# A change to a kernel

A Trainium2 kernel in raw Bass. Each change is traced through the code before it is run; then its result is given, and at the end why.

## The inputs

The reference program's inputs, by name, type and shape:

~~~text
x: float32 [8, 128, 128]
ctx_1024: float32 [8, 77, 128]
mask_BxS2_bk0: bool [8, 77]
L0_xattn_ln_x_w: float32 [128]
L0_xattn_ln_x_b: float32 [128]
L0_xattn_ln_l_w: float32 [128]
L0_xattn_ln_l_b: float32 [128]
L0_xattn_Wq: float32 [128, 512]
L0_xattn_Wkv: float32 [128, 1024]
L0_xattn_q_scale: float32 [64]
L0_xattn_k_scale: float32 [64]
L0_xattn_Wo: float32 [512, 128]
L0_xattn_ln_o_w: float32 [128]
L0_xattn_ln_o_b: float32 [128]
L0_ffn_gate_w: float32 [8, 128]
L0_ffn_w1: float32 [8, 512, 128]
L0_ffn_w2: float32 [8, 128, 512]
L0_ffn_w3: float32 [8, 512, 128]
L1_xattn_Wq: float32 [128, 1024]
L1_xattn_Wk: float32 [128, 1024]
L1_xattn_Wv: float32 [128, 1024]
L1_xattn_Wo: float32 [1024, 128]
L1_ffn_w_gate: float32 [384, 128]
L1_ffn_w_up: float32 [384, 128]
L1_ffn_w_down: float32 [128, 384]
~~~

## The kernel

This version passes the check below. Parts that the changes do not touch are left out, as marked.

~~~python
from contextlib import ExitStack
import numpy as np
import concourse.bass as bass
from concourse import mybir
F32 = mybir.dt.float32
F32R = mybir.dt.float32r
BF16 = mybir.dt.bfloat16
I32 = mybir.dt.int32
U8 = mybir.dt.uint8
ALU = mybir.AluOpType
ACT = mybir.ActivationFunctionType
AX = mybir.AxisListType
NB, P, D = 8, 128, 128
TOK = NB * P
CR = 77
CTX = NB * CR
HALF = TOK // 2
CHALF = CTX // 2
H0, H1, DH = 8, 16, 64
C0, C1 = H0 * DH // P, H1 * DH // P
KEYS0 = P + CR
NE, FF = 8, 512
# ... lines 23 to 25 left out
CQ = FFQ // P
QBLK = 32
YCOL = 512 - D
LN_EPS = 1e-5
L2_EPS2 = 1e-24
NEG = 1e30
MAGIC = 1.5 * 2.0 ** 23
QMAX = 32767.0
RSQRT_SEED = float(0x5F3759DF)
def two_layer_kernel(nc, a, out):
    ctx = ExitStack()
    with ctx:
        def sb(name, shape, dt=F32):
            return ctx.enter_context(nc.sbuf_tensor(name, shape, dt))
        def sem(name):
            return ctx.enter_context(nc.semaphore(name))
        ps = ctx.enter_context(nc.psum_tensor("ps", [P, 8, 512], F32))
        x = sb("x", [P, NB, D])
        xn = sb("xn", [P, NB, D])
        cn = sb("cn", [P, NB, D])
        feat = sb("feat", [P, 2, TOK + CTX], F32R)
        kt1 = sb("kt1", [P, C1, CTX])
        qk = sb("qk", [P, 8, TOK])
        kc = sb("kc", [P, C0, CTX])
        vv = sb("vv", [P, 16, 512])
        sq = sb("sq", [P, 4, 512])
        wraw = [sb(f"wraw{i}", [P, 1536]) for i in range(2)]
        wsp = [sb(f"wsp{i}", [P, 2, 1536], F32R) for i in range(2)]
        kv1w = sb("kv1w", [P, 2, 2048], F32R)
# ... lines 55 to 57 left out
        qst = sb("qst", [P, C1, P])
        kst = sb("kst", [P, C0 * KEYS0])
        ident = sb("ident", [P, P])
        lno = sb("lno", [P, 2, D])
# ... lines 62 to 68 left out
        st = sb("st", [P, 16, 6])
        mv = sb("mv", [P, 16, 2])
        var = sb("var", [P, 16])
        rstd = sb("rstd", [P, 16])
        nmr = sb("nmr", [P, NB])
        nt = sb("nt", [P, 192])
        rn = sb("rn", [P, 192])
        rqst = sb("rqst", [P, H0])
        mx = sb("mx", [P, H1])
# ... lines 78 to 82 left out
        magic = sb("magic", [P, 4])
        xf = x[:].rearrange("p b d -> p (b d)")
        xnf = xn[:].rearrange("p b d -> p (b d)")
        cnf = cn[:].rearrange("p b d -> p (b d)")
        ktf = kt1[:].rearrange("p c k -> p (c k)")
        featf = ktf[:, 0:TOK + CTX]
        qkf = qk[:].rearrange("p c k -> p (c k)")
        kcf = kc[:].rearrange("p c k -> p (c k)")
        vvf = vv[:].rearrange("p c k -> p (c k)")
# ... lines 92 to 98 stand in the diff
        hid = qkf[:, 1024:2048].rearrange("p (s n) -> p s n", s=2)
        ytmp = qkf[:, 2048:3072].rearrange("p (s n) -> p s n", s=2)
        yacc = qkf[:, 3072:4096]
        wteb = qkf[:, 4096:5120]
        hidsp = kv1w[:].rearrange("p s n -> p (s n)")[:, 0:2048].rearrange("p (a s n) -> p a s n", a=2, s=2)
        NQ = CQ * TOK
        upb, gab, sgb, prb = qkf[:, 0:NQ], qkf[:, NQ:2 * NQ], vvf[:, 0:NQ], vvf[:, NQ:2 * NQ]
        SX, IX, SU, IU, SG, IG, SG2, IG2, SO, IO, UX = range(1, 12)
        rkhi, rklo = feat[0:H0, 0, :], feat[0:H0, 1, :]
        hselr = wsp[1][0:H0, 0, 0:C0 * P]
        wo0 = sqf[:, C1 * D:(C1 + C0) * D].rearrange("p (c d) -> p c d", c=C0)
        wqn = kcf[:, 0:3 * CQ * D].rearrange("p (c d) -> p c d", d=D)
        rt = kcf[:, 3 * CQ * D:3 * CQ * D + 12 * NB * NE].rearrange("p (k n) -> p k n", n=NB * NE)
        hsel = pt[0:H0, 0, :]
        wqs = kcf[:, 2048:2048 + 9 * CQ * D // QBLK].rearrange("p (k n) -> p k n", k=3)
# ... lines 114 to 116 left out
        loads = {}
        def load_sem(name):
            loads[name] = sem("ld_" + name)
# ... lines 120 to 127 left out
        ac = sem("act_chain")
        s_norm1, s_cnorm1 = sem("latents_normed"), sem("ctx_normed")
# ... lines 130 to 146 left out
        s_st0 = sem("qk_staged0")
        s_s0, s_nb0, s_ex0 = sem("scores0"), sem("bias0"), sem("probs0")
        s_mx0 = sem("max0")
# ... lines 150 to 155 stand in the diff
        s_xn, s_xt, s_xhi, s_xlo = sem("x_normed"), sem("xt_psum"), sem("xt_hi"), sem("xt_lo")
        s_gw, s_lg, s_rex, s_rin = sem("gate_split"), sem("logits"), sem("route_exp"), sem("route_in")
        s_wte = sem("token_weights")
# ... lines 159 to 162 left out
        s_yt, s_ya = sem("y_weighted"), sem("y_added")
        s_msub = sem("moe_split_hi")
        s_yT = sem("moe_out_tok")
        s_wq, s_wqt, s_wqhi, s_wqf, s_wqlo = (sem("wq_dequant"), sem("wqT_psum"), sem("wqT_hi"), sem("wqT_f32"),
                                              sem("wqT_lo"))
        s_q1w = sem("q1w_split")
        s_q1, s_q1a, s_q1d = sem("q1_psum"), sem("q1_sb_act"), sem("q1_sb_dve")
        s_st1, s_s1, s_mx1, s_sub1 = sem("qk_staged1"), sem("scores1"), sem("max1"), sem("shifted1")
# ... lines 171 to 177 left out
        s_x4, s_xqt, s_xsc = sem("x4_normed"), sem("x4T_psum"), sem("x4_scale")
        s_xqm, s_xqhi, s_xqlo = sem("x_ints_magic"), sem("x_ints_hi"), sem("x_ints_lo")
        s_ug, s_uge = sem("gate_up_psum"), sem("gate_up_sb")
        s_magic = sem("magic_cols")
# ... lines 182 to 201 left out
        def v_out(t):
            return (s_va if v_on_act(t) else s_vd), sum(v_on_act(u) == v_on_act(t) for u in range(t + 1))
        def v_bank(t):
# ... lines 205 to 210 stand in the diff
            return (part * HALF, HALF) if part < 2 else (TOK + (part - 2) * CHALF, CHALF)
        def kdst(c, part):
            if part < 2:
                return qk[:, C0 + c, part * HALF:(part + 1) * HALF]
            return kc[:, c, (part - 2) * CHALF:(part - 1) * CHALF]
        def tile_cols(t):
            return (t * P, P) if t < NB else (TOK + (t - NB) * CR, CR)
        block = ctx.enter_context(nc.Block())
        @block.sync
        def _(sp):
            def load(dst, src, name):
                sp.dma_start(dst, src).then_inc(loads[name], 16)
# ... lines 223 to 237 left out
            for e in range(2):
                sp.dma_start(wraw[e][:], a["moe"][e]).then_inc(ld_moe[e], 16)
# ... lines 240 to 243 left out
            with sp.Fori(0, NE // 2 - 1) as i:
                for par in range(2):
                    sp.wait_ge(s_msp[par], i * MP + MP)
                    sp.dma_start(wraw[par][:].unsqueeze(1), a["moe"].rearrange("e p n -> p e n")
                                 [:, bass.ds(i * 2 + (2 + par), 1), :]).then_inc(ld_moe[par], 16)
            sp.wait_ge(s_msp[0], NE // 2 * MP)
            load(wraw[0][:, 0:1024], a["W1q"], "q1")
            sp.wait_ge(s_res, 2)
            sp.dma_start(out.rearrange("b t d -> t b d"), xn[:]).then_inc(s_out, 16)
            sp.wait_ge(s_out, 16)
        @block.gpsimd
        def _(pool):
            g = nc.gpsimd
            n = [0]
            def link(ins):
                n[0] += 1
                ins.then_inc(pl, 1)
                pool.wait_ge(pl, n[0])
# ... lines 262 to 267 left out
            g.memset(magic[:, 0:1], MAGIC).then_inc(s_magic, 1)
            g.memset(magic[:, 1:2], -MAGIC).then_inc(s_magic, 1)
            g.memset(magic[:, 2:3], 0.0).then_inc(s_magic, 1)
            pool.wait_ge(loads["mask"], 16)
            g.tensor_scalar(maskb[0:1, :], mask8, -1.0, NEG, ALU.add, ALU.mult).then_inc(s_mask, 1)
            def split(dst, lo_cols, raw, s):
                k, w = lo_cols
                link(g.tensor_copy(dst[:, 0, k:k + w], raw))
                g.tensor_tensor(dst[:, 1, k:k + w], raw, dst[:, 0, k:k + w].bitcast(F32), ALU.subtract).then_inc(s, 1)
            for i, k in enumerate((slice(0, 512), slice(512, 1536))):
                pool.wait_ge(s_w0hi, i + 1)
                g.tensor_tensor(wsp[0][:, 1, k], wraw[0][:, k], wsp[0][:, 0, k].bitcast(F32),
                                ALU.subtract).then_inc(s_w0, 1)
            pool.wait_ge(loads["gate"], 16)
            split(gatesp, (0, NE), gatew[:], s_gw)
            pool.wait_ge(loads["kv1k"], 16)
            split(kv1w, (0, 512), wraw[1][:, 0:512], s_kv1w)
            split(kv1w, (512, 512), wraw[1][:, 512:1024], s_kv1w)
# ... lines 286 to 291 stand in the diff
                if not first:
                    pool.wait_ge(s_s0, b * 2 + (hf - 1))
                g.tensor_copy(qst[:, c, :], qk[:, c, bass.ds(b * P, P)]).then_inc(s_st0, 1)
                g.tensor_copy(kstv0[:, c, 0:P], qk[:, ck, bass.ds(b * P, P)]).then_inc(s_st0, 1)
                g.tensor_copy(kstv0[:, c, P:KEYS0], kc[:, c, bass.ds(b * CR, CR)]).then_inc(s_st0, 1)
# ... lines 297 to 299 left out
                g.tensor_copy(rqst[:, 4 * hf:4 * hf + 4], rn[:, bass.ds(b * H0 + 4 * hf, 4)]).then_inc(s_st0, 1)
# ... lines 301 to 308 left out
            pool.wait_ge(loads["ctxraw"], 16)
# ... lines 310 to 317 left out
            pool.wait_ge(s_ys0, NB)
            def add_expert(e):
                for th in range(2):
                    pool.wait_ge(s_yt, e * 2 + (th + 1))
                    g.tensor_tensor(yacc[:, th * HALF:(th + 1) * HALF], yacc[:, th * HALF:(th + 1) * HALF],
                                    ytmp[:, th, :], ALU.add).then_inc(s_ya, 1)
            for th in range(2):
                g.memset(yacc[:, th * HALF:(th + 1) * HALF], 0.0).then_inc(s_ya, 1)
            with pool.Fori(0, NE // 2 - 1) as i:
                for par in range(2):
                    for j in range(MP):
                        k = slice(j * FF, (j + 1) * FF)
                        pool.wait_ge(s_msub, i * (2 * MP) + (par * MP + j + 1))
                        g.tensor_tensor(wsp[par][:, 1, k], wraw[par][:, k], wsp[par][:, 0, k].bitcast(F32),
                                        ALU.subtract).then_inc(s_msp[par], 1)
                    e = i * 2 + par
                    pool.wait_ge(s_ya, e * 2 + 2)
                    add_expert(e)
# ... lines 336 to 359 stand in the diff
        @block.scalar
        def _(act):
            s = nc.scalar
            def load(dst, src, name):
                act.dma_start(dst, src).then_inc(loads[name], 16)
            load(ident[:], a["ident"], "ident")
# ... lines 366 to 370 left out
            for name, k in (("w0", slice(0, 512)), ("w0kv", slice(512, 1536))):
                act.wait_ge(loads[name], 16)
                s.activation(wsp[0][:, 0, k], wraw[0][:, k], ACT.Copy).then_inc(s_w0hi, 1)
            act.wait_ge(loads["hsel"], 16)
            s.activation(hselr, hsel, ACT.Copy).then_inc(s_hsel, 1)
# ... lines 376 to 381 left out
            for i in range(4):
                k, w = cols(i)
                act.wait_ge(s_ff1, i + 1)
                s.activation(feat[:, 0, k:k + w], featf[:, k:k + w], ACT.Copy).then_inc(s_fhi1, 1)
            nq = nk = 0
            act.wait_ge(s_qks, 1)
            def v_evac(t):
                r = tile_cols(t)[1]
                act.wait_ge(s_pv, t + 1)
                s.activation(vv[0:r, t, :], ps[0:r, v_bank(t), :], ACT.Copy).then_inc(s_va, 1)
# ... lines 392 to 413 left out
            for i in range(4):
                k, w = cols(i)
                act.wait_ge(s_rkp, i + 1)
                s.activation(rkhi[:, k:k + w], ps[0:H0, row_bank(i), 0:w], ACT.Copy).then_inc(s_rkhi, 1)
# ... lines 418 to 424 left out
            def ot_evac0(b):
                act.wait_ge(s_ot0, b + 1)
                s.activation(ot[:, 0:C0, :], ps[:, 7, :], ACT.Copy).then_inc(s_ots0, 1)
            def body0(b, first=False, last=False):
# ... lines 429 to 434 left out
                if not last:
# ... lines 436 to 439 left out
            exps0(0, 0)
            exps0(0, 1)
            body0(0, first=True)
# ... lines 443 to 466 stand in the diff
                if not (isinstance(e, int) and e == 0):
                    act.wait_ge(s_yt, e * 2)
                s.activation(wteb[:, th * HALF:(th + 1) * HALF], ps[:, 6 + th, :], ACT.Copy).then_inc(s_wbs, 1)
            def silu_step(e, i, first=False):
# ... lines 471 to 473 left out
                s.activation(silu[:, i % 2, :], ps[:, i % 2, :], ACT.Silu).then_inc(s_sil, 1)
            def moe(e, first=False, last=False):
                for i in range(8):
# ... lines 477 to 482 left out
                    s.activation(hidsp[:, 0, slot, :], hid[:, slot, :], ACT.Copy).then_inc(s_hhi, 1)
                    if i in (5, 6) and not first:
                        token_weights(e, i - 5)
                    if i == 2 and first:
                        for k in range(2):
                            act.wait_ge(s_rin, k + 1)
                            s.activation(rt[:, 6 + k, :], rt[:, 6 + k, :], ACT.Exp).then_inc(s_rex, 1)
# ... lines 490 to 494 left out
            with act.Fori(1, NE - 1) as e:
                moe(e)
            moe(NE - 1, last=True)
            for i in range(3):
# ... lines 499 to 504 stand in the diff
                act.wait_ge(s_q1, i + 1)
                s.activation(qk[:, c, half * HALF:(half + 1) * HALF], ps[:, 4 + (i // 2) % 2, :], ACT.Copy,
                             scale=DH ** -0.5).then_inc(s_q1a, 1)
            def exps1(b, hf):
                act.wait_ge(s_sub1, b * 2 + (hf + 1))
                v = prv1[:, 8 * hf:8 * hf + 8, 0:CR]
                s.activation(v, v, ACT.Exp).then_inc(s_ex1, 1)
            def pt_evac1(b, g):
# ... lines 513 to 515 left out
                s.activation(pt[0:CR, g % 2, :], ps[0:CR, 4 + g % 2, :], ACT.Copy).then_inc(s_pta1, 1)
            def ot_evac1(b, k):
                act.wait_ge(s_ot1, b * 2 + (k + 1))
                s.activation(ot[:, 4 * k:4 * k + 4, :], ps[:, 4 + k, :], ACT.Copy).then_inc(s_ota1, 1)
            def body1(b, first=False, last=False):
# ... lines 521 to 530 left out
                if not last:
# ... lines 532 to 534 left out
            body1(0, first=True)
            with act.Fori(1, NB - 1) as b:
                body1(b)
# ... lines 538 to 544 stand in the diff
                t = prb[:, i * HALF:(i + 1) * HALF]
                s.activation(t, ps[:, i, :], ACT.Identity, bias=magic[:, 0:1], scale=qs[:, IX:IX + 1])\
                    .then_inc(s_xqm, 1)
# ... lines 548 to 553 stand in the diff
                k = i % (2 * CQ)
                act.wait_ge(s_ug, i + 1)
                s.activation(dst[:, k * HALF:(k + 1) * HALF], ps[:, 2 + i % 4, :], ACT.Copy).then_inc(s_uge, 1)
            def chunk(buf, c):
                return buf[:, c * TOK:(c + 1) * TOK]
# ... lines 559 to 573 left out
        def _(dve):
            v = nc.vector
            n = [0]
            def link(*steps):
                n[0] += 1
                steps[-1].then_inc(dv, 1)
                dve.wait_ge(dv, n[0])
            def rsqrt(y, xx, t):
                link(v.tensor_scalar(t.bitcast(I32), xx.bitcast(I32), 1, None, ALU.logical_shift_right))
                link(v.tensor_scalar(y.bitcast(I32), t.bitcast(I32), -1.0, RSQRT_SEED, ALU.mult, ALU.add))
                for step in range(3):
                    link(v.tensor_tensor(t, y, y, ALU.mult))
                    link(v.scalar_tensor_tensor(out=t, in0=xx, scalar=-0.5, in1=t, op0=ALU.mult, op1=ALU.mult))
                    last = v.scalar_tensor_tensor(out=y, in0=t, scalar=1.5, in1=y, op0=ALU.add, op1=ALU.mult)
# ... lines 588 to 594 stand in the diff
                link(i1)
                for dst, src, rows, k in sets:
                    for t in range(NB):
                        i1 = v.bn_aggr(mv[0:rows, k + t, :], st[0:rows, k + t, :])
                link(i1)
                for dst, src, rows, k in sets:
                    i1 = v.tensor_scalar(var[0:rows, k:k + NB], mv[0:rows, k:k + NB, 1], eps, None, ALU.add)
                link(i1)
                lo, hi = min(k for *_, k in sets), max(k for *_, k in sets) + NB
                link(rsqrt(rstd[:, lo:hi], var[:, lo:hi], nt[:, lo:hi]))
                for dst, src, rows, k in sets:
# ... lines 606 to 612 stand in the diff
            for t in range(NB):
                v.bn_stats(st[:, t, :], x[:, t, :])
            dve.wait_ge(loads["ctx"], 16)
            for t in range(NB):
                i1 = v.bn_stats(st[0:CR, NB + t, :], cn[0:CR, t, :])
            link(i1)
            for t in range(NB):
                v.bn_aggr(mv[:, t, :], st[:, t, :])
                i1 = v.bn_aggr(mv[0:CR, NB + t, :], st[0:CR, NB + t, :])
# ... lines 622 to 625 left out
            v.scalar_tensor_tensor(out=nmr[0:CR, :], in0=mv[0:CR, NB:2 * NB, 0], scalar=-1.0,
                                   in1=rstd[0:CR, NB:2 * NB], op0=ALU.mult, op1=ALU.mult).then_inc(s_nmr, 1)
            for t in range(NB):
                i1 = v.tensor_scalar(xn[:, t, :], x[:, t, :], mv[:, t, 0:1], rstd[:, t:t + 1], ALU.subtract, ALU.mult)
                if t % 4 == 3:
                    i1.then_inc(s_norm1, 1)
            dve.wait_ge(loads["vec"], 16)
            v.scalar_tensor_tensor(out=qks[:], in0=vec[:, 4:5], scalar=8.0, in1=vec[:, 5:6], op0=ALU.mult,
                                   op1=ALU.mult).then_inc(s_qks, 1)
            def feat_affine(i):
# ... lines 636 to 638 left out
                v.tensor_scalar(featf[:, k:k + w], ps[:, i, 0:w], vec[:, wb:wb + 1], vec[:, wb + 1:wb + 2], ALU.mult,
                                ALU.add).then_inc(s_ff1, 1)
            def feat_lo(i):
# ... lines 642 to 644 left out
                v.tensor_tensor(feat[:, 1, k:k + w], featf[:, k:k + w], feat[:, 0, k:k + w].bitcast(F32),
                                ALU.subtract).then_inc(s_flo1, 1)
# ... lines 647 to 655 left out
            for kind, c, part in ORDER:
# ... lines 657 to 660 left out
                if kind == "v" and not v_on_act(c):
                    r = tile_cols(c)[1]
                    dve.wait_ge(s_pv, c + 1)
                    v.tensor_copy(vv[0:r, c, :], ps[0:r, v_bank(c), :]).then_inc(s_vd, 1)
# ... lines 665 to 668 left out
            rsqrt(rn[:], n2, nt[:]).then_inc(s_rn, 1)
            for i in range(4):
                k, w = cols(i)
                dve.wait_ge(s_rkhi, i + 1)
                v.tensor_tensor(rklo[:, k:k + w], ps[0:H0, row_bank(i), 0:w], rkhi[:, k:k + w].bitcast(F32),
                                ALU.subtract).then_inc(s_rkt, 1)
# ... lines 675 to 681 left out
            def smax0(b, hf):
                dve.wait_ge(s_s0, b * 2 + (hf + 1))
                dve.wait_ge(s_st0, b * 8 + (4 * hf + 4))
                v.tensor_reduce(mx[:, 4 * hf:4 * hf + 4].rearrange("p (i j) -> p j i", j=2),
                                ps[:, 2 * hf:2 * hf + 2, 0:2 * KEYS0].rearrange("p j (i k) -> p j i k", i=2),
                                AX.X, ALU.max, negate=True).then_inc(s_mx0, 1)
# ... lines 688 to 695 left out
            def rsum0(b, k):
# ... lines 697 to 699 left out
                v.reciprocal(rsum[:, 4 * k:4 * k + 4], sums[:, 4 * k:4 * k + 4]).then_inc(s_rs0, 1)
            def scale0(b, first=False):
# ... lines 702 to 705 left out
                v.tensor_tensor(cnf[:, 0:512].rearrange("p (h d) -> p h d", h=H0),
                                ps[:, 6, :].rearrange("p (h d) -> p h d", h=H0),
                                rsum[:, 0:H0].unsqueeze(2).to_broadcast([P, H0, DH]), ALU.mult).then_inc(s_on0, 1)
# ... lines 709 to 715 stand in the diff
                pt_evac0(b, 1)
                if not last:
                    smax0(b + 1, 0)
# ... lines 719 to 721 left out
                if not last:
# ... lines 723 to 730 left out
            body0(0, first=True)
            with dve.Fori(1, NB - 1) as b:
                body0(b)
# ... lines 734 to 749 stand in the diff
                return rt[:, i, :].rearrange("p (b e) -> p b e", e=NE)
            def bc(col):
                return col.unsqueeze(2).to_broadcast([P, NB, NE])
# ... lines 753 to 755 left out
            rank_c = rt[:, RANK, :].rearrange("p (b e) -> p b e", e=NE)
            for e in range(NE):
                i1 = v.memset(rank_c[:, :, e], float(NE - e))
# ... lines 759 to 767 left out
            def softmax_in(src, m, e):
                v.tensor_tensor(R(e), R(src), bc(m), ALU.subtract).then_inc(s_rin, 1)
# ... lines 770 to 805 left out
            def weigh(e, th, first=False):
                dve.wait_ge(s_yy, e * 8 + (7 + th))
                dve.wait_ge(s_wbs, e * 2 + (th + 1))
                if not first:
                    dve.wait_ge(s_ya, e * 2 + 2)
                v.tensor_tensor(ytmp[:, th, :], ps[:, 4 + th, :], wteb[:, th * HALF:(th + 1) * HALF],
                                ALU.mult).then_inc(s_yt, 1)
            def stage_weights(e, first=False):
# ... lines 814 to 816 left out
                v.tensor_copy(wtes[:], wtef[:, bass.ds(e * NB, NB)]).then_inc(s_wst, 1)
            def product(e, i, first=False):
                dve.wait_ge(s_u, e * 8 + (i + 1))
                dve.wait_ge(s_sil, e * 8 + (i + 1))
                if not first:
# ... lines 822 to 827 stand in the diff
                    if not (last and i == 7):
                        product(e, i + 1, first and i == 0)
                    if not first and i < 2:
                        weigh(e - 1, i, first=isinstance(e, int) and e == 1)
# ... lines 832 to 837 stand in the diff
                        stage_weights(e)
                    if 2 <= i < 2 + MP and loaded is not None:
                        k = slice((i - 2) * FF, (i - 1) * FF)
                        dve.wait_ge(ld_moe[par], loaded)
                        dve.wait_ge(s_yy, e * 8)
                        v.tensor_copy(wsp[par][:, 0, k], wraw[par][:, k]).then_inc(s_msub, 1)
# ... lines 844 to 888 stand in the diff
                if not (isinstance(b, int) and b == 0):
                    dve.wait_ge(s_on1, b * 2 + (k - 1))
                h = slice(8 * k, 8 * k + 8)
                v.tensor_reduce(sums[:, h], prv1[:, h, 0:CR], AX.X, ALU.add).then_inc(s_sum1, 1)
                dve.wait_ge(s_sum1, b * 2 + (k + 1))
                v.reciprocal(rsum[:, h], sums[:, h]).then_inc(s_rs1, 1)
# ... lines 895 to 903 left out
            def add_y1(b):
                dve.wait_ge(s_y1, b + 1)
                xb = xf[:, bass.ds(b * D, D)]
                v.tensor_tensor(xb, xb, ps[:, 0, YCOL:YCOL + D], ALU.add).then_inc(s_x3, 1)
            def body1(b, first=False, last=False):
# ... lines 909 to 914 left out
                if not last:
                    dve.wait_ge(s_pt1, b * 4 + 4)
                    sub1(b + 1, 1)
                if not first:
# ... lines 919 to 924 stand in the diff
                body1(b)
# ... lines 926 to 933 stand in the diff
            def global_scale(inv, scale, unit=None):
                k = gcount[0]
# ... lines 936 to 939 left out
                link(v.tensor_reduce(q(0), ps[:, 7, 0:P], AX.X, ALU.max))
                link(v.tensor_scalar(scale, q(0), 1.0 / QMAX if unit is None else q(UX), 1e-12, ALU.mult, ALU.max))
                last = v.reciprocal(inv, scale)
                if unit is not None:
                    link(last)
                    last = v.tensor_tensor(inv, inv, unit, ALU.mult)
# ... lines 946 to 949 left out
            v.tensor_reduce(q(0), xnf, AX.X, ALU.max, **v_abs).then_inc(s_am, 1)
            global_scale(q(IX), q(SX)).then_inc(s_xsc, 1)
            dve.wait_ge(s_xsc, 1)
            for i in range(2):
                dve.wait_ge(s_xqhi, i + 1)
                v.scalar_tensor_tensor(out=feat[:, 1, i * HALF:(i + 1) * HALF], in0=prb[:, i * HALF:(i + 1) * HALF],
                                       scalar=MAGIC, in1=feat[:, 0, i * HALF:(i + 1) * HALF].bitcast(F32),
                                       op0=ALU.subtract, op1=ALU.subtract).then_inc(s_xqlo, 1)
# ... lines 958 to 962 left out
            def gate_ints(c):
                link(v.tensor_scalar(chunk(gab, c), chunk(gab, c), q(IG), MAGIC, ALU.mult, ALU.add))
                v.tensor_scalar(chunk(gab, c), chunk(gab, c), MAGIC, None, ALU.subtract).then_inc(s_gint, 1)
# ... lines 966 to 971 left out
            for i in range(2 * CQ):
                i1 = absmax(i)
            link(i1)
            v.tensor_reduce(q(0), rt[:, 0, 0:2 * CQ], AX.X, ALU.max).then_inc(s_am, 1)
# ... lines 976 to 996 left out
            for c in range(CQ):
# ... lines 998 to 1001 left out
                i1 = v.tensor_reduce(rt[:, 2, c:c + 1], chunk(prb, c), AX.X, ALU.max, **v_abs)
# ... lines 1003 to 1017 left out
        def _(pe):
            t_ = nc.tensor
            def mm3(dst, lhs, rhs, start=True, stop=True, **kw):
                t_.matmul(dst, lhs[0], rhs[1], start=start, stop=False, **kw)
                t_.matmul(dst, lhs[1], rhs[0], start=False, stop=False, **kw)
                return t_.matmul(dst, lhs[0], rhs[0], start=False, stop=stop, **kw)
            def two(buf, k, w):
                return buf[:, 0, k:k + w], buf[:, 1, k:k + w]
# ... lines 1026 to 1114 left out
            def scores0(b, hf):
# ... lines 1116 to 1118 left out
                for i in range(2):
                    for j in range(2):
                        c = 2 * hf + i
                        t_.matmul(ps[:, 2 * hf + j, i * KEYS0:(i + 1) * KEYS0], qst[DH * j:DH * (j + 1), c, :],
                                  kstv0[DH * j:DH * (j + 1), c, :], start=(i == 0), stop=False,
                                  skip_group_check=True)
# ... lines 1125 to 1139 left out
            def pv0(b, g):
# ... lines 1141 to 1143 left out
                for i in range(2):
                    h = 2 * g + i
                    dst = ps[:, 6, h * DH:(h + 1) * DH]
                    t_.matmul(dst, pt[:, g % 2, 2 * i * P:(2 * i + 1) * P],
                              vvf[:, bass.ds(b * 512 + h * DH, DH)], start=True, stop=False,
                              skip_group_check=True)
# ... lines 1150 to 1153 left out
            def ot0(b):
                pe.wait_ge(s_on0, b + 1)
                for c in range(C0):
                    ins = t_.transpose(ps[:, 7, c * P:(c + 1) * P], cnf[:, c * P:(c + 1) * P], ident[:])
                ins.then_inc(s_ot0, 1)
            def y0(b):
                pe.wait_ge(s_ots0, b + 1)
                for c in range(C0):
                    ins = t_.matmul(ps[:, 7, 0:D], ot[:, c, :], wo0[:, c, :], start=(c == 0), stop=(c == C0 - 1))
                ins.then_inc(s_y0, 1)
# ... lines 1164 to 1180 left out
            pe.wait_ge(loads["wo0"], 16)
# ... lines 1182 to 1186 left out
                key_norms(i)
            pe.wait_ge(s_kfin, len(KFIN))
            body0(0, first=True)
# ... lines 1190 to 1220 stand in the diff
                ins = mm3(ps[:, 6, t * NE:(t + 1) * NE], two(feat, t * P, P), two(gatesp, 0, NE))
            ins.then_inc(s_lg, 1)
            def gu(e, par, i):
                c, th = i // 2, i % 2
                if not (isinstance(e, int) and e == 0 and i < 2):
                    pe.wait_ge(s_sil, e * 8 + (i - 1))
                rhs = two(feat, th * HALF, HALF)
                mm3(ps[:, i % 2, :], two(wsp[par], c * P, P), rhs).then_inc(s_g, 1)
# ... lines 1229 to 1232 left out
            def y(e, par, i):
                c, th = i // 2, i % 2
                pe.wait_ge(s_hhi, e * 8 + (i + 1))
                pe.wait_ge(s_hlo, e * 8 + (i + 1))
                if c == 0 and not (isinstance(e, int) and e == 0):
                    pe.wait_ge(s_yt, e * 2 + (th - 1))
# ... lines 1239 to 1261 left out
            pe.wait_ge(s_v1e, 2 * NB)
# ... lines 1263 to 1265 left out
            expert(1, 1, 2)
            with pe.Fori(1, NE // 2 - 1) as i:
                expert(i * 2, 0, i + 1)
# ... lines 1269 to 1274 stand in the diff
            for i in range(3):
# ... lines 1276 to 1308 stand in the diff
                if g < 2:
                    if not (isinstance(b, int) and b == 0):
                        pe.wait_ge(s_pta1, b * 4 + (g - 1))
                elif not (isinstance(b, int) and b == 0):
                    pe.wait_ge(s_ota1, b * 2 + (g - 3))
                for i in range(4):
                    ins = t_.transpose(ps[0:CR, 4 + g % 2, i * P:(i + 1) * P], prv1[:, 4 * g + i, 0:CR], ident[:])
                ins.then_inc(s_pt1, 1)
            def pv1(b, g):
# ... lines 1318 to 1320 left out
                for i in range(4):
                    h = 4 * g + i
                    k = (h % 8) * DH
                    ins = t_.matmul(ps[:, 6 + g // 2, k:k + DH], pt[0:CR, g % 2, i * P:(i + 1) * P],
                                    vvf[0:CR, bass.ds(b * 1024 + h * DH, DH)], start=True, stop=True,
                                    skip_group_check=True)
# ... lines 1327 to 1342 left out
            def body1(b, first=False, last=False):
# ... lines 1344 to 1353 left out
                if not last:
                    scores1(b + 1, 1)
                pts1(b, 2)
                pts1(b, 3)
                if not first:
# ... lines 1359 to 1369 stand in the diff
                body1(b)
            body1(NB - 1, last=True)
            pe.wait_ge(s_pta1, 4 * NB)
# ... lines 1373 to 1375 left out
            gcount = [0]
            def global_max():
                k = gcount[0]
# ... lines 1379 to 1386 stand in the diff
            global_max()
            pe.wait_ge(s_wqlo, 1)
            for i in range(4 * CQ):
# ... lines 1390 to 1393 left out
                mm3(ps[:, 2 + i % 4, :], two(wsp[1], chunk * P, P), two(feat, (i % 2) * HALF, HALF))\
# ... lines 1395 to 1439 left out
~~~

## The check

Each version is built for the chip and then run in the instruction-level simulator with its race detector on. The run must end, and the outputs must be finite and agree with the reference within bounds. A version can fail by a data race, a semaphore race, a deadlock, NaN or inf, wrong values, a read of memory that it has not written, or a refusal by the build. The simulator fills memory that was never written with NaN and refuses most reads of bytes that still belong to an earlier tile.

## Change 1, to the kernel above

~~~diff
--- before.py
+++ after.py
@@ -92,7 +92,7 @@
         sqf = sq[:].rearrange("p c k -> p (c k)")
         wo1 = sqf[:, 0:C1 * D].rearrange("p (c d) -> p c d", c=C1)
         kstv0 = kst[:, 0:C0 * KEYS0].rearrange("p (c k) -> p c k", c=C0)
-        kstv1 = kst[:, 0:C1 * CR].rearrange("p (c k) -> p c k", c=C1)
+        kstv1 = wraw[0][:, 0:C1 * 2 * CR].rearrange("p (c k) -> p c k", c=C1)
         prv0 = pr[:].rearrange("p (h k) -> p h k", h=H0)
         prv1 = pr[:].rearrange("p (h k) -> p h k", h=H1)
         silu = qkf[:, 0:1024].rearrange("p (s n) -> p s n", s=2)
@@ -150,6 +150,7 @@
         s_pt0, s_pta0, s_ptd0 = sem("pt0_psum"), sem("pt0_sb_act"), sem("pt0_sb_dve")
         s_pv0, s_rs0, s_on0 = sem("pv0"), sem("rsum0"), sem("o0_scaled")
         s_ot0, s_ots0, s_y0, s_ys0 = sem("ot0_psum"), sem("ot0_sb"), sem("y0_psum"), sem("y0_sb")
+        s_xb = sem("x_plus_bias")
         s_cs = sem("ctxraw_split")
         s_kv1w = sem("kv1_weights_split")
         s_k1, s_k1e, s_v1, s_v1e = sem("k1_psum"), sem("k1_sb"), sem("v1_psum"), sem("v1_sb")
@@ -205,6 +206,7 @@
             return (2, 3, 7)[t % 3]
         def row_bank(part):
             return (0, 1, 4, 5)[part]
+        XT_BANK = (4, 2)
         def kfin_bank(i):
             return (6, 7, 4, 5)[i % 4]
         def cols(part):
@@ -286,6 +288,9 @@
             pool.wait_ge(loads["kv1v"], 16)
             split(kv1w, (1024, 512), wraw[0][:, 0:512], s_kv1w)
             split(kv1w, (1536, 512), wraw[0][:, 512:1024], s_kv1w)
+            pool.wait_ge(loads["lno"], 16)
+            pool.wait_ge(s_norm1, 2)
+            g.tensor_tensor(x[:], x[:], lno[:, 1:2, :].to_broadcast([P, NB, D]), ALU.add).then_inc(s_xb, 1)
             def stage0(b, hf, first=False):
                 c = slice(2 * hf, 2 * hf + 2)
                 ck = slice(C0 + 2 * hf, C0 + 2 * hf + 2)
@@ -336,24 +341,33 @@
             pool.wait_ge(loads["q1"], 16)
             pool.wait_ge(s_yy, 8 * (NE - 1))
             split(wsp[0], (0, 1024), wraw[0][:, 0:1024], s_q1w)
-            for e in (NE - 2, NE - 1):
-                pool.wait_ge(s_ya, e * 2 + 2)
-                add_expert(e)
+            pool.wait_ge(s_ya, (NE - 2) * 2 + 2)
+            add_expert(NE - 2)
             pool.wait_ge(s_wqf, 3)
             pool.wait_ge(s_wqhi, 3)
             g.tensor_tensor(wsp[1][:, 1, 0:3 * CQ * D], wraw[1][:, 0:3 * CQ * D],
                             wsp[1][:, 0, 0:3 * CQ * D].bitcast(F32), ALU.subtract).then_inc(s_wqlo, 1)
             def stage1(b, hf, first=False):
                 c = slice(4 * hf, 4 * hf + 4)
+                if not (isinstance(b, int) and b == 0 and hf == 0):
+                    pool.wait_ge(s_st1, b * 6 + 3 * hf)
                 if not first:
                     pool.wait_ge(s_s1, b * 2 + (hf - 1))
                 pool.wait_ge(s_k1e, 2 * C1)
                 g.tensor_copy(qst[:, c, :], qk[:, c, bass.ds(b * P, P)]).then_inc(s_st1, 1)
-                g.tensor_copy(kstv1[:, c, :], kt1[:, c, bass.ds(b * CR, CR)]).then_inc(s_st1, 1)
-            pool.wait_ge(s_q1a, 8)
-            pool.wait_ge(s_q1d, 8)
+                for j in range(2):
+                    pool.wait_ge(s_st1, b * 6 + (3 * hf + j + 1))
+                    pool.wait_ge(s_k1e, 2 * C1)
+                    g.tensor_copy(kstv1[DH * j:DH * (j + 1), c, CR * j:CR * (j + 1)],
+                                  kt1[DH * j:DH * (j + 1), c, bass.ds(b * CR, CR)]).then_inc(s_st1, 1)
+            pool.wait_ge(s_q1w, 1)
+            link(g.memset(wraw[0][:, 0:C1 * 2 * CR], 0.0))
+            pool.wait_ge(s_q1a, C1 // 2)
+            pool.wait_ge(s_q1d, C1 // 2)
             stage1(0, 0, first=True)
             stage1(0, 1, first=True)
+            pool.wait_ge(s_q1a, C1)
+            pool.wait_ge(s_q1d, C1)
             with pool.Fori(1, NB) as b:
                 stage1(b, 0)
                 stage1(b, 1)
@@ -443,24 +457,28 @@
             with act.Fori(1, NB - 1) as b:
                 body0(b)
             body0(NB - 1, last=True)
-            ot_evac0(NB - 1)
             def k1_evac(i):
                 c, half = i // 2, i % 2
                 act.wait_ge(s_k1, i + 1)
-                s.activation(kt1[:, c, half * CHALF:(half + 1) * CHALF], ps[:, i % 2, 0:CHALF],
+                s.activation(kt1[:, c, half * CHALF:(half + 1) * CHALF], ps[:, i % 4, 0:CHALF],
                              ACT.Copy).then_inc(s_k1e, 1)
             def v1_evac(i):
                 act.wait_ge(s_v1, i + 1)
-                s.activation(vv[0:CR, i, :], ps[0:CR, i % 2, :], ACT.Copy).then_inc(s_v1e, 1)
+                s.activation(vv[0:CR, i, :], ps[0:CR, i % 4, :], ACT.Copy).then_inc(s_v1e, 1)
             act.wait_ge(s_cs, 1)
             for i in range(2 * C1):
                 k1_evac(i)
+                if i == 1:
+                    ot_evac0(NB - 1)
             for i in range(2 * NB):
                 v1_evac(i)
             def feat_hi(n0):
                 for i in range(2):
                     act.wait_ge(s_xt, n0 + i + 1)
-                    s.activation(feat[:, 0, i * HALF:(i + 1) * HALF], ps[:, 2 + i, :], ACT.Copy).then_inc(s_xhi, 1)
+                    s.activation(feat[:, 0, i * HALF:(i + 1) * HALF], ps[:, XT_BANK[n0 // 2] + i, :],
+                                 ACT.Copy).then_inc(s_xhi, 1)
+            act.wait_ge(s_magic, 3)
+            s.activation(magic[:, 3:4], magic[:, 2:3], ACT.Silu).then_inc(ac, 1)
             feat_hi(0)
             def token_weights(e, th):
                 act.wait_ge(s_wb, e * 2 + (th + 1))
@@ -499,6 +517,8 @@
                 act.wait_ge(s_wqt, i + 1)
                 s.activation(wsp[1][:, 0, i * FFQ:(i + 1) * FFQ], ps[:, 4 + i, 0:FFQ], ACT.Copy).then_inc(s_wqhi, 1)
                 s.activation(wraw[1][:, i * FFQ:(i + 1) * FFQ], ps[:, 4 + i, 0:FFQ], ACT.Copy).then_inc(s_wqf, 1)
+            act.wait_ge(ac, 1)
+            s.activation(magic[:, 3:4], magic[:, 2:3], ACT.Exp).then_inc(ac, 1)
             feat_hi(2)
             for i in range(0, 16, 2):
                 c, half = i % C1, i // C1
@@ -538,7 +558,6 @@
             body1(NB - 1, last=True)
             ot_evac1(NB - 1, 0)
             ot_evac1(NB - 1, 1)
-            act.wait_ge(s_magic, 3)
             act.wait_ge(s_xsc, 1)
             for i in range(2):
                 act.wait_ge(s_xqt, i + 1)
@@ -548,6 +567,7 @@
                 act.wait_ge(s_xqm, i + 1)
                 s.activation(feat[:, 0, i * HALF:(i + 1) * HALF], t, ACT.Identity,
                              bias=magic[:, 1:2]).then_inc(s_xqhi, 1)
+            act.wait_ge(ac, 2)
             s.activation(magic[:, 3:4], magic[:, 2:3], ACT.Sigmoid)
             for i in range(4 * CQ):
                 dst = gab if i < 2 * CQ else upb
@@ -588,7 +608,7 @@
                     if step < 2:
                         link(last)
                 return last
-            def layer_norm(sets, eps=LN_EPS):
+            def layer_norm(sets, done, eps=LN_EPS):
                 for dst, src, rows, k in sets:
                     for t in range(NB):
                         i1 = v.bn_stats(st[0:rows, k + t, :], src[0:rows, t, :])
@@ -606,7 +626,8 @@
                     for t in range(NB):
                         i1 = v.tensor_scalar(dst[0:rows, t, :], src[0:rows, t, :], mv[0:rows, k + t, 0:1],
                                              rstd[0:rows, k + t:k + t + 1], ALU.subtract, ALU.mult)
-                return i1
+                        if t % 4 == 3:
+                            i1.then_inc(done, 1)
             v.memset(n2, 1.0)
             link(v.memset(var[:], 1.0))
             dve.wait_ge(loads["x"], 16)
@@ -709,7 +730,8 @@
             def y_evac0(b):
                 dve.wait_ge(s_y0, b + 1)
                 dve.wait_ge(s_y0, 1)
-                v.tensor_copy(xnf[:, bass.ds(b * D, D)], ps[:, 7, 0:D]).then_inc(s_ys0, 1)
+                v.tensor_copy(xnf[:, bass.ds(b * D, D)], ps[:, 7, 0:D])
+                v.bn_stats(st[:, bass.ds(b, 1), :], ps[:, 7, 0:D]).then_inc(s_ys0, 1)
             def body0(b, first=False, last=False):
                 rsum0(b, 0)
                 pt_evac0(b, 0)
@@ -734,16 +756,25 @@
             body0(NB - 1, last=True)
             y_evac0(NB - 1)
             dve.wait_ge(s_ys0, NB)
-            link(layer_norm([(xn, xn, P, 0)]))
             dve.wait_ge(loads["lno"], 16)
-            link(v.tensor_tensor(xn[:], xn[:], lno[:, 0:1, :].to_broadcast([P, NB, D]), ALU.mult))
-            link(v.tensor_tensor(xn[:], xn[:], lno[:, 1:2, :].to_broadcast([P, NB, D]), ALU.add))
-            link(v.tensor_tensor(xf, xf, xnf, ALU.add))
-            layer_norm([(xn, x, P, 0)]).then_inc(s_xn, 1)
+            for t in range(NB):
+                i1 = v.bn_aggr(mv[:, t, :], st[:, t, :])
+            link(i1)
+            for t in range(NB):
+                v.scalar_tensor_tensor(out=xn[:, t, :], in0=xn[:, t, :], scalar=mv[:, t, 0:1], in1=lno[:, 0, :],
+                                       op0=ALU.subtract, op1=ALU.mult)
+            link(v.tensor_scalar(var[:, 0:NB], mv[:, 0:NB, 1], LN_EPS, None, ALU.add))
+            link(rsqrt(rstd[:, 0:NB], var[:, 0:NB], nt[:, 0:NB]))
+            dve.wait_ge(s_xb, 1)
+            for t in range(NB):
+                i1 = v.scalar_tensor_tensor(out=x[:, t, :], in0=xn[:, t, :], scalar=rstd[:, t:t + 1], in1=x[:, t, :],
+                                            op0=ALU.mult, op1=ALU.add)
+            link(i1)
+            layer_norm([(xn, x, P, 0)], s_xn)
             def feat_lo_x(n0):
                 for i in range(2):
                     dve.wait_ge(s_xhi, n0 + i + 1)
-                    v.tensor_tensor(feat[:, 1, i * HALF:(i + 1) * HALF], ps[:, 2 + i, :],
+                    v.tensor_tensor(feat[:, 1, i * HALF:(i + 1) * HALF], ps[:, XT_BANK[n0 // 2] + i, :],
                                     feat[:, 0, i * HALF:(i + 1) * HALF].bitcast(F32), ALU.subtract).then_inc(s_xlo, 1)
             feat_lo_x(0)
             def R(i):
@@ -822,6 +853,24 @@
                     dve.wait_ge(s_hhi, e * 8 + (i - 1))
                     dve.wait_ge(s_hlo, e * 8 + (i - 1))
                 v.tensor_tensor(hid[:, i % 2, :], silu[:, i % 2, :], ps[:, 2 + i % 2, :], ALU.mult).then_inc(s_h, 1)
+            wblk = wqn.rearrange("p c (k w) -> p (c k) w", w=QBLK)
+            nblk = 3 * CQ * D // QBLK
+            wmax, wscale, winv = (wqs[:, i, :] for i in range(3))
+            def wbc(col):
+                return col.unsqueeze(2).to_broadcast([P, nblk, QBLK])
+            def dequant(k):
+                if k == 2:
+                    dve.wait_ge(loads["wqn"], 48)
+                    link(v.tensor_reduce(wmax, wblk, AX.X, ALU.max, apply_absolute_value=True))
+                if k == 3:
+                    link(v.tensor_scalar(wscale, wmax, 1.0 / 7.0, 1e-12, ALU.mult, ALU.max))
+                    link(v.reciprocal(winv, wscale))
+                if k == 4:
+                    link(v.tensor_tensor(wblk, wblk, wbc(winv), ALU.mult))
+                if k == 5:
+                    link(v.tensor_scalar(wblk, wblk, MAGIC, MAGIC, ALU.add, ALU.subtract))
+                if k == 6:
+                    v.tensor_tensor(wblk, wblk, wbc(wscale), ALU.mult).then_inc(s_wq, 1)
             def moe(e, first=False, last=False, loaded=None, par=None):
                 for i in range(8):
                     slot = i % 2
@@ -832,6 +881,8 @@
                     dve.wait_ge(s_hhi, e * 8 + (i + 1))
                     v.tensor_tensor(hidsp[:, 1, slot, :], hid[:, slot, :], hidsp[:, 0, slot, :].bitcast(F32),
                                     ALU.subtract).then_inc(s_hlo, 1)
+                    if last:
+                        dequant(i)
                     if first:
                         route(i)
                     elif i == 1:
@@ -844,45 +895,38 @@
             product(0, 0, first=True)
             moe(0, first=True)
             moe(1, loaded=32, par=0)
-            dve.wait_ge(loads["wqn"], 48)
-            wblk = wqn.rearrange("p c (k w) -> p (c k) w", w=QBLK)
-            nblk = 3 * CQ * D // QBLK
-            wmax, wscale, winv = (wqs[:, i, :] for i in range(3))
-            def wbc(col):
-                return col.unsqueeze(2).to_broadcast([P, nblk, QBLK])
-            link(v.tensor_reduce(wmax, wblk, AX.X, ALU.max, apply_absolute_value=True))
-            link(v.tensor_scalar(wscale, wmax, 1.0 / 7.0, 1e-12, ALU.mult, ALU.max))
-            link(v.reciprocal(winv, wscale))
-            link(v.tensor_tensor(wblk, wblk, wbc(winv), ALU.mult))
-            link(v.tensor_scalar(wblk, wblk, MAGIC, MAGIC, ALU.add, ALU.subtract))
-            v.tensor_tensor(wblk, wblk, wbc(wscale), ALU.mult).then_inc(s_wq, 1)
             with dve.Fori(1, NE // 2 - 1) as i:
                 moe(i * 2, loaded=i * 16 + 16, par=1)
                 moe(i * 2 + 1, loaded=i * 16 + 32, par=0)
             moe(NE - 2, loaded=16 * (NE // 2), par=1)
             moe(NE - 1, last=True)
-            weigh(NE - 1, 0)
-            weigh(NE - 1, 1)
+            for th in range(2):
+                weigh(NE - 1, th)
+                dve.wait_ge(s_yt, 2 * NE - 1 + th)
+                v.tensor_tensor(yacc[:, th * HALF:(th + 1) * HALF], yacc[:, th * HALF:(th + 1) * HALF],
+                                ytmp[:, th, :], ALU.add).then_inc(s_ya, 1)
             for i in range(2):
                 dve.wait_ge(s_yT, i + 1)
                 i1 = v.tensor_tensor(xf[:, i * HALF:(i + 1) * HALF], xf[:, i * HALF:(i + 1) * HALF], ps[:, i, :],
                                      ALU.add)
             link(i1)
-            layer_norm([(xn, x, P, 0)]).then_inc(s_xn, 1)
+            layer_norm([(xn, x, P, 0)], s_xn)
             feat_lo_x(2)
-            for i in range(1, 16, 2):
+            def q1_evac(i):
                 c, half = i % C1, i // C1
                 dve.wait_ge(s_q1, i + 1)
-                v.tensor_scalar(qk[:, c, half * HALF:(half + 1) * HALF], ps[:, (i // 2) % 2, :], DH ** -0.5, None,
+                v.tensor_scalar(qk[:, c, half * HALF:(half + 1) * HALF], ps[:, 6 + (i // 2) % 2, :], DH ** -0.5, None,
                                 ALU.mult).then_inc(s_q1d, 1)
+            for i in range(1, 14, 2):
+                q1_evac(i)
             def sub1(b, hf):
                 def S():
                     return ps[:, 2 * hf:2 * hf + 2, 0:4 * CR].rearrange("p j (i k) -> p j i k", i=4)
-                m = mx[:, 8 * hf:8 * hf + 8].rearrange("p (i j) -> p j i", j=2)
+                m = mx[:, 8 * hf:8 * hf + 8].rearrange("p (j i) -> p j i", j=2)
                 dve.wait_ge(s_s1, b * 2 + (hf + 1))
                 v.tensor_reduce(m, S(), AX.X, ALU.max).then_inc(s_mx1, 1)
                 dve.wait_ge(s_mx1, b * 2 + (hf + 1))
-                v.tensor_tensor(prv1[:, 8 * hf:8 * hf + 8, 0:CR].rearrange("p (i j) k -> p j i k", j=2), S(),
+                v.tensor_tensor(prv1[:, 8 * hf:8 * hf + 8, 0:CR].rearrange("p (j i) k -> p j i k", j=2), S(),
                                 m.unsqueeze(3).to_broadcast([P, 2, 4, CR]), ALU.subtract).then_inc(s_sub1, 1)
             def sums1(b, k):
                 dve.wait_ge(s_ex1, b * 2 + (k + 1))
@@ -919,6 +963,7 @@
                     add_y1(b - 1)
                 scale1(b, 1, first)
             sub1(0, 0)
+            q1_evac(15)
             sub1(0, 1)
             body1(0, first=True)
             with dve.Fori(1, NB - 1) as b:
@@ -926,8 +971,8 @@
             body1(NB - 1, last=True)
             add_y1(NB - 1)
             dve.wait_ge(s_x3, NB)
-            layer_norm([(xn, x, P, 0)]).then_inc(s_x4, 1)
-            dve.wait_ge(s_x4, 1)
+            layer_norm([(xn, x, P, 0)], s_x4)
+            dve.wait_ge(s_x4, 2)
             gcount = [0]
             def q(i):
                 return qs[:, i:i + 1]
@@ -1190,31 +1235,38 @@
             with pe.Fori(1, NB - 1) as b:
                 body0(b)
             body0(NB - 1, last=True)
-            ot0(NB - 1)
-            y0(NB - 1)
+            def key1(i):
+                c, half = i // 2, i % 2
+                if i >= 4:
+                    pe.wait_ge(s_k1e, i - 3)
+                mm3(ps[:, i % 4, 0:CHALF], two(kv1w, c * P, P), two(feat, TOK + half * CHALF, CHALF))\
+                    .then_inc(s_k1, 1)
             pe.wait_ge(s_cs, 1)
             pe.wait_ge(s_kv1w, 4)
             pe.wait_ge(s_ex0, 2 * NB)
-            for i in range(2 * C1):
-                c, half = i // 2, i % 2
-                if i >= 2:
-                    pe.wait_ge(s_k1e, i - 1)
-                mm3(ps[:, i % 2, 0:CHALF], two(kv1w, c * P, P), two(feat, TOK + half * CHALF, CHALF))\
-                    .then_inc(s_k1, 1)
-            pe.wait_ge(s_k1e, 2 * C1)
+            key1(0)
+            key1(1)
+            ot0(NB - 1)
+            key1(2)
+            key1(3)
+            y0(NB - 1)
+            for i in range(4, 2 * C1):
+                key1(i)
             for i in range(2 * NB):
                 b, half = i // 2, i % 2
-                if i >= 2:
-                    pe.wait_ge(s_v1e, i - 1)
-                mm3(ps[0:CR, i % 2, :], two(feat, TOK + b * CR, CR), two(kv1w, 1024 + half * 512, 512))\
+                if i >= 4:
+                    pe.wait_ge(s_v1e, i - 3)
+                else:
+                    pe.wait_ge(s_k1e, 2 * C1 - 3 + i)
+                mm3(ps[0:CR, i % 4, :], two(feat, TOK + b * CR, CR), two(kv1w, 1024 + half * 512, 512))\
                     .then_inc(s_v1, 1)
             def feat_t(k):
-                pe.wait_ge(s_xn, k)
                 for t in range(NB):
-                    ins = t_.transpose(ps[:, 2 + t // 4, (t % 4) * P:(t % 4 + 1) * P], xn[:, t, :], ident[:])
+                    pe.wait_ge(s_xn, 2 * k + t // 4 + 1)
+                    ins = t_.transpose(ps[:, XT_BANK[k] + t // 4, (t % 4) * P:(t % 4 + 1) * P], xn[:, t, :], ident[:])
                     if t % 4 == 3:
                         ins.then_inc(s_xt, 1)
-            feat_t(1)
+            feat_t(0)
             pe.wait_ge(s_gw, 1)
             pe.wait_ge(s_xlo, 2)
             for t in range(NB):
@@ -1269,6 +1321,11 @@
                 expert(i * 2 + 1, 1, i + 2)
             expert(NE - 2, 0, NE // 2)
             expert(NE - 1, 1, None)
+            for t in range(NB):
+                pe.wait_ge(s_ya, 2 * NE + 1 + t // 4)
+                ins = t_.transpose(ps[:, t // 4, (t % 4) * P:(t % 4 + 1) * P], yacc[:, t * P:(t + 1) * P], ident[:])
+                if t % 4 == 3:
+                    ins.then_inc(s_yT, 1)
             pe.wait_ge(s_wq, 1)
             pe.wait_ge(s_yt, 2 * NE)
             pe.wait_ge(s_wbs, 2 * NE)
@@ -1276,33 +1333,26 @@
                 for c in range(CQ):
                     ins = t_.transpose(ps[:, 4 + i, c * P:(c + 1) * P], wqn[:, i * CQ + c, :], ident[:])
                 ins.then_inc(s_wqt, 1)
-            pe.wait_ge(s_ya, 2 * NE + 2)
-            for t in range(NB):
-                ins = t_.transpose(ps[:, t // 4, (t % 4) * P:(t % 4 + 1) * P], yacc[:, t * P:(t + 1) * P], ident[:])
-                if t % 4 == 3:
-                    ins.then_inc(s_yT, 1)
-            feat_t(2)
+            feat_t(1)
             pe.wait_ge(s_q1w, 1)
             pe.wait_ge(s_wqf, 3)
-            for i in range(2 * C1):
+            def query1(i):
                 c, half = i % C1, i // C1
                 pe.wait_ge(s_xlo, 3 + half)
                 if i // 2 >= 2:
                     pe.wait_ge(s_q1a if i % 2 == 0 else s_q1d, i // 2 - 1)
-                mm3(ps[:, (4 if i % 2 == 0 else 0) + (i // 2) % 2, :], two(wsp[0], c * P, P),
+                mm3(ps[:, (4 if i % 2 == 0 else 6) + (i // 2) % 2, :], two(wsp[0], c * P, P),
                     two(feat, half * HALF, HALF)).then_inc(s_q1, 1)
             def scores1(b, hf):
-                pe.wait_ge(s_st1, b * 4 + (2 * hf + 2))
+                pe.wait_ge(s_st1, b * 6 + (3 * hf + 3))
                 if not (isinstance(b, int) and b == 0):
                     pe.wait_ge(s_sub1, b * 2 + (hf - 1))
                     if hf == 0 and not (isinstance(b, int) and b < 3):
                         pe.wait_ge(s_x3, b - 2)
                 for i in range(4):
-                    for j in range(2):
-                        c = 4 * hf + i
-                        ins = t_.matmul(ps[:, 2 * hf + j, i * CR:(i + 1) * CR], qst[DH * j:DH * (j + 1), c, :],
-                                        kstv1[DH * j:DH * (j + 1), c, :], start=True, stop=True,
-                                        skip_group_check=True)
+                    c = 4 * hf + i
+                    ins = t_.matmul(ps[:, 2 * hf + i // 2, (i % 2) * 2 * CR:(i % 2 + 1) * 2 * CR], qst[:, c, :],
+                                    kstv1[:, c, :], start=True, stop=True, skip_group_check=True)
                 ins.then_inc(s_s1, 1)
             def pts1(b, g):
                 pe.wait_ge(s_ex1, b * 2 + (g // 2 + 1))
@@ -1359,11 +1409,15 @@
                     y1(b - 1, 2 * NB if last else None)
                 pv1(b, 2)
                 pv1(b, 3)
+            for i in range(14):
+                query1(i)
+            scores1(0, 0)
+            query1(14)
+            scores1(0, 1)
+            query1(15)
             pe.wait_ge(loads["wo1"], 16)
             pe.wait_ge(s_q1a, C1)
             pe.wait_ge(s_q1d, C1)
-            scores1(0, 0)
-            scores1(0, 1)
             body1(0, first=True)
             body1(1)
             with pe.Fori(2, NB - 1) as b:
@@ -1379,8 +1433,8 @@
                 gcount[0] += 1
                 pe.wait_ge(s_am, k + 1)
                 t_.transpose(ps[:, 7, 0:P], qs[:, 0:1].to_broadcast([P, P]), ident[:]).then_inc(s_gmb, 1)
-            pe.wait_ge(s_x4, 1)
             for t in range(NB):
+                pe.wait_ge(s_x4, t // 4 + 1)
                 ins = t_.transpose(ps[:, t // 4, (t % 4) * P:(t % 4 + 1) * P], xn[:, t, :], ident[:])
                 if t % 4 == 3:
                     ins.then_inc(s_xqt, 1)
~~~

### Trace

1. Hunks in order.
- `kstv1` moves from `kst` to `wraw[0][:, 0:C1*2*CR]` (1232 of 1536 columns).
- New semaphore `s_xb`; new `XT_BANK = (4, 2)`.
- Pool: `x += lno[:,1]` before stage0; `add_expert(NE-1)` removed; `stage1` makes three increments of `s_st1`; memset of `wraw[0]`; earlier q1 waits.
- ACT: `ot_evac0(NB-1)` moved into the k1 loop; k1/v1 over four banks; dummy activations on `magic[:,3:4]` with `ac`; `s_magic` wait moved earlier.
- DVE: `layer_norm` increments `done` twice; `bn_stats` in `y_evac0`; fused norm and residual; `dequant` inside the last expert; last expert added on DVE; odd q1 in banks 6/7; `(j i)` head order; `s_x4` to 2.
- PE: `key1` interleaved with ot0/y0; `feat_t(0/1)`; yT before wqT; `query1`; K=128 `scores1`; split waits.

2. Pool add on `x`. Who still reads raw `x`? `bn_stats` ran earlier on DVE, and `xn` comes from `x` with `s_norm1` at t=3 and t=7; the wait for 2 covers both. DVE reads `x` again only after `dve.wait_ge(s_xb, 1)`. The `lno` load is issued in unprinted lines; `lno` has its own buffer, so nothing printed holds that load back.

3. `y_evac0`. The copy carries no increment; `bn_stats(st[:, bass.ds(b,1), :])` does. ScalarE/VectorE/GpSimdE queues are strict FIFO per the Trainium skill (PSUM page), so the increment on the later DVE instruction covers the copy; bank 7 is released after both reads. `st` entries 0..7 were consumed by the first norm. The destination is [P,1,6], six values per partition, as before.

4. Fused math. Old: x + (y−m)·r·g + beta. New: xn=(y−m)·g, then xn·r + (x+beta). Equal. `mv` is linked before its use as scalar; the `var` link follows the xn writes on the same queue; `rstd` is linked, and the final x write is linked before `layer_norm`.

5. `s_xn`: each norm adds 2. `feat_t(0)` waits 1 then 2; `feat_t(1)` waits 3 then 4. Banks 4/5 for k=0 and 2/3 for k=1; `feat_hi(0)`, `feat_hi(2)` and `feat_lo_x` index `XT_BANK[n0//2]` alike. Are banks 4/5 free at k=0? They held transposed probabilities, which pv0 needs evacuated, and `ot0(NB-1)` follows through `s_on0`. Free.

6. key1: i=0..3 take banks 0..3, after `s_ex0 >= 2*NB`, so the scores are read. i=4 waits `s_k1e>=1`; i=15 waits 12, the evacuation of i=11 in bank 3. v1: i=0 waits 13, the evacuation of key 12 in bank 0; i=3 waits 16; i=4 waits `s_v1e>=1`. Can PE and ACT block each other? PE: key 0, 1, ot0, key 2, 3, y0 (needs `s_ots0`). ACT: evac 0, 1, ot_evac0. key 4 needs evac 0 only. No cycle. Lines that raise `s_cs` are partly unprinted; pool waits for `s_ys0` only after the printed start of that block.

7. Last expert's add. Let NE=8. `s_ya`: 2 memsets plus 14 through expert 6 is 16. `weigh(7,0)` waits 16, so pool's adds are complete before DVE touches `yacc`. `s_yt` after weigh(7,0) is 15, the wait is 15+0; then 16. DVE raises `s_ya` to 17 and 18. PE waits 2·8+1+t//4, 17 and 18, and reads the matching half. Could pool's increments meet 17? Pool ends at 16, so no. Banks 0/1 were read by Silu, which precedes the products and hence the weigh. Free.

8. `dequant`. The i=2..6 steps are linked in sequence, and only the last raises `s_wq`; PE waits for it before wqT. The buffers are the same `kcf` ranges and the load wait for 48 stays. The wqT banks 4..6 follow `s_yt` 16 and `s_wbs` 16.

9. `stage1` counts. (0,0): qst gives 1; j=0 waits 1, gives 2; j=1 waits 2, gives 3. (0,1): waits 3, ends 6. b=1: waits 6, and j=0 waits 7. b=7, hf=1: waits 45, ends 48. scores1(b,hf) waits b·6+3hf+3: 3, 6, …, 48. Reuse waits `s_s1` b·2+hf−1, the score of the previous b and same hf.

10. Does the block-diagonal buffer hold only defined data? `s_q1w>=1` ends the last read of columns 0:1024; columns 1024:1232 were read by expert splits, which the SP wait on `s_msp[0]` precedes. The linked memset zeroes all 1232. Copies put head j on partitions 64j..64j+63, columns 77j..; off-diagonal zeros stay for every b.

11. `scores1`: K=128, N=154, two matmuls a bank, 308 columns, below YCOL=384. Head 8hf+2i+j lies at bank i//2, slot 2(i%2)+j, so head = 8hf+4·bank+slot. `sub1` uses `(j i)` with j the bank, in `m` and in `prv1`. Values match. The `start=True` regions are disjoint and complete in one matmul each.

12. Query order. PE: 0..13, scores(0,0), 14, scores(0,1), 15. DVE: odd 1..13, sub1(0,0), 15, sub1(0,1). Pool needs four of each evacuation; i=0..7 are half 0, which holds block 0. b=1 waits for 8 of each. query1(15) waits `s_q1d>=6`, already raised. No cycle. Banks 4/5 and 6/7: wqT ended by `s_wqf` 3; pts1 and pv1 start after both C1 waits. scores banks 2/3 follow `s_xlo` 4 at i=8; banks 0/1 were read by the DVE residual before its norm.

13. `ac`: Silu raises 1, Exp waits 1 and raises 2, Sigmoid waits 2. Other uses of `ac` are not printed. `s_magic>=3` precedes the first read of `magic[:,2:3]`, and the later reads of columns 0:2 sit behind it on the same queue.

14. `s_x4`: 2 increments; PE waits 1 and 2 for t=0..3 and 4..7, DVE waits 2. Banks 0/1 were last read by DVE ahead of that norm.

15. No fault follows from the printed lines. The riskiest new access is the zeroed `wraw[0]` as block-diagonal keys, closed by `pool.wait_ge(s_q1w, 1)` with the linked memset and by the `s_st1` waits. Residual doubt lies in unprinted uses of `ac`, the issue point of the `lno` load and the [P,1,6] `bn_stats` output. The forecast is a pass.

Verdict before the run: it passes the check (chance of passing: 78 in 100).

### Result

The version passed the check.

## Why change 1 passed

A near version failed with a data race:

~~~text
RaceCondition: Serialization hazard (Pool instruction with Q7 core 4 reading SBUF partitions 64-79 then Pool instruction with Q7 core 0 reading SBUF partitions 64-79): the earlier instruction is Pool instruction #143 and engine Pool is only synchronized with Pool instructions through #142 when the current instruction issues; two Q7 cores both reading, or both writing, the same 16 SBUF partitions at the same time can corrupt data and hang the Pool engine (seen on trn2 hardware). Make the Pool engine wait for the earlier instruction's completion before it issues the current one.
Earlier instruction:
[cut]
~~~

From that version to this one:

~~~diff
--- before.py
+++ after.py
@@ -350,4 +350,6 @@
             def stage1(b, hf, first=False):
                 c = slice(4 * hf, 4 * hf + 4)
+                if not (isinstance(b, int) and b == 0 and hf == 0):
+                    pool.wait_ge(s_st1, b * 6 + 3 * hf)
                 if not first:
                     pool.wait_ge(s_s1, b * 2 + (hf - 1))
@@ -355,4 +357,6 @@
                 g.tensor_copy(qst[:, c, :], qk[:, c, bass.ds(b * P, P)]).then_inc(s_st1, 1)
                 for j in range(2):
+                    pool.wait_ge(s_st1, b * 6 + (3 * hf + j + 1))
+                    pool.wait_ge(s_k1e, 2 * C1)
                     g.tensor_copy(kstv1[DH * j:DH * (j + 1), c, CR * j:CR * (j + 1)],
                                   kt1[DH * j:DH * (j + 1), c, bass.ds(b * CR, CR)]).then_inc(s_st1, 1)
~~~

The place most easily broken is `stage1`, where the key copy was cut into two 64-partition copies, `kstv1[DH * j:DH * (j + 1), c, ...]`. The j = 1 copy starts at partition 64. The deciding rule comes from the message: two Q7 cores may not both read, or both write, the same 16 partitions at once. Cores count from the operand's start partition, so core 0 of the j = 1 copy serves 64–79. In the `qst` copy, which starts at 0, core 4 serves 64–79. The skill's GPSIMD page adds that consecutive Pool instructions are no barrier between cores.

The near version lacks the `s_st1` waits. Its pair, core 4 reading then core 0 reading 64–79, is likely the `qst` copy followed by the j = 1 copy; the message does not name the lines. Here `pool.wait_ge(s_st1, b * 6 + (3 * hf + j + 1))` asks 2 before the first j = 1 copy, when both earlier copies are complete. `pool.wait_ge(s_st1, b * 6 + 3 * hf)` does the same from a j = 1 copy to the next `qst` copy; that pair alone is not run. In the passing kernel one full-height copy started at partition 0, so each core kept its own partitions.

On a chip. No chip run of this version is shown, and a pass in the simulator leaves that open.

The trace in hindsight. The forecast was right. Step 9 decided the risky place: its counts 3, 6, 45 and 48 recount correctly, but it treats the waits as arithmetic and never names the two-core hazard they close, so the pass rests on only part of the reason. Step 12 is false in "already raised": `query1(15)` waits for `s_q1d` at 6, while the waits ahead of it guarantee fewer (`query1(13)` asks 5, the staging asks 4). It still cannot block, because DVE issues its seven evacuations, i = 1 to 13, before `sub1(0, 0)`. Step 10 states one order backwards: the SP wait on `s_msp[0]` follows the expert splits that raise it, and the `q1` load that Pool waits for follows that wait, so its conclusion holds. Step 5 rested on left-out lines for what banks 4/5 held, step 6 for `s_cs`, step 13 for other uses of `ac`. The result settles step 15's doubts on `ac`, the `lno` load and the [P,1,6] output, for the checker.

To carry over. When a Pool copy is split so that one part starts at a partition above 0, count the Q7 cores from that start and check for a completion wait or an explicit drain between it and each other Pool instruction, next to it or not, in which another core also reads, or also writes, the same 16 partitions.
